# A change to a kernel

A Trainium2 kernel in raw Bass. Each change is traced through the code before it is run; then its result is given, and at the end why.

## The inputs

From the reference program:

~~~python
kernel_name = 'mk_vit_tower_d1_tok_img1024_r4_361add'
~~~

The reference program's inputs, by name, type and shape:

~~~text
x: float32 [16, 1, 1024, 256]
L0_tok_W1: float32 [256, 128]
L0_tok_b1: float32 [128]
L0_tok_W2: float32 [128, 1]
L0_tok_b2: float32 [1]
L0_attn_W_k: float32 [256, 256]
L0_attn_W_v: float32 [256, 256]
L0_attn_W_q: float32 [256, 256]
L0_ffn_W1: float32 [8, 1024, 256]
L0_ffn_b1: float32 [8, 1024]
L0_ffn_W2: float32 [8, 256, 1024]
L0_ffn_b2: float32 [8, 256]
~~~

## The kernel

This version passes the check below.

~~~python
import concourse.bass as bass
from concourse import mybir
from contextlib import ExitStack
STEPS, BATCH, DIM = 16, 1024, 256
HIDDEN = 128
BLOCKS, BLK = 32, 8
GROUPS, INTER = 8, 1024
LN_EPS, NORM_EPS = 1e-5, 1e-6
P = 128
KT = DIM // P
SLOTS = STEPS * BATCH // P
LANES = BATCH // P
PER_GROUP = SLOTS // GROUPS
QUAD = 4
PLANE = BLOCKS * BLK
STATE = BLK * PLANE
HALF = STATE // 2
OT = INTER // P
L_XT = 25
L_TOK = 23
L_XW = 14
L_SOFT = 17
L_LN1 = 11
L_KEY = 9
L_SUM = 6
L_SEED = 5
L_NORM = 4
L_INV = 3
L_RET = 2
L_DEL = 1
L_UPD = 0
L_QRY = -1
L_OUT = -2
L_STAT2 = -3
L_LN2 = -6
L_FFN = -8
L_WC = 6
WC_PLAN = {0: ("product", 0, 0), 1: ("product", 0, 1), 2: ("transpose", 0, None),
           4: ("product", 1, 0), 5: ("product", 1, 1), 6: ("transpose", 1, None)}
FIRST_TURN, LAST_TURN = -L_XT, SLOTS - 1 - L_FFN
LOOP_FROM = 11
LOOP_TURNS = 16
LOOP_COUNT = (SLOTS - L_XT - LOOP_FROM) // LOOP_TURNS
LOOP_TO = LOOP_FROM + LOOP_COUNT * LOOP_TURNS
def vit_tower_kernel(nc, x_rows, x_cols, tok_w1, tok_b1, tok_w2, tok_b2, w_k, w_q, w_v,
                     ffn_w1, ffn_w2, ffn_b2, out):
    f32 = mybir.dt.float32
    i32 = mybir.dt.int32
    ALU = mybir.AluOpType
    ACT = mybir.ActivationFunctionType
    AX = mybir.AxisListType
    ctx = ExitStack()
    with ctx:
        def sb(name, shape, dt=f32):
            return ctx.enter_context(nc.sbuf_tensor(name, shape, dt))
        def pb(name, shape):
            return ctx.enter_context(nc.psum_tensor(name, shape, f32))
        def sem(name):
            return ctx.enter_context(nc.semaphore(name))
        state = sb("state", [P, LANES, STATE])
        ret_prod = sb("ret_prod", [P, STATE])
        out_prod = sb("out_prod", [P, STATE])
        xt_in = sb("xt_in", [P, 2, QUAD, KT, P])
        x_in = sb("x_in", [P, 2, QUAD, DIM])
        xw = sb("xw", [P, 16, DIM])
        xn = sb("xn", [P, 2, DIM])
        xnT = sb("xnT", [P, 16, KT, P])
        key = sb("key", [P, 8, DIM])
        key_sq = sb("key_sq", [P, 8, DIM])
        nkey = sb("nkey", [P, 4, DIM])
        deltaT = sb("deltaT", [P, 2, KT, P])
        silu = sb("silu", [P, 2, DIM])
        outT = sb("outT", [P, 2, KT, P])
        h2 = sb("h2", [P, 8, DIM])
        xn2 = sb("xn2", [P, 2, DIM])
        xn2T = sb("xn2T", [P, 2, KT, P])
        th = sb("th", [P, QUAD, P])
        w1g = sb("w1g", [P, OT, DIM + 1])
        w2g = sb("w2g", [P, OT, DIM])
        b2g = sb("b2g", [P, KT])
        wcT_half = sb("wcT_half", [P, DIM])
        wc_next = sb("wc_next", [P, KT, DIM])
        bc_next = sb("bc_next", [P, DIM])
        bc_col = sb("bc_col", [P, KT])
        wc = sb("wc", [P, KT, DIM])
        bc = sb("bc", [P, DIM])
        wk_s = sb("wk_s", [P, KT, DIM])
        wq_s = sb("wq_s", [P, KT, DIM])
        wv_s = sb("wv_s", [P, KT, DIM])
        tw1 = sb("tw1", [P, KT, HIDDEN])
        tb1 = sb("tb1", [P, 1])
        tw2 = sb("tw2", [P, 1])
        tb2 = sb("tb2", [P, 1])
        ident = sb("ident", [P, P])
        eul = sb("eul", [P, QUAD])
        mone = sb("mone", [P, QUAD])
        mhalf = sb("mhalf", [P, QUAD])
        energy = sb("energy", [P, 2, QUAD])
        sm = sb("sm", [P, 3, QUAD])
        weight = sb("weight", [P, 2, QUAD])
        sum1 = sb("sum1", [P, 2])
        dev = sb("dev", [P, DIM])
        nmean1 = sb("nmean1", [P, 2, QUAD])
        dev_sq1 = sb("dev_sq1", [P, 2, QUAD])
        sum2 = sb("sum2", [P, 2])
        nmean2 = sb("nmean2", [P, 2, QUAD])
        dev_sq2 = sb("dev_sq2", [P, 2, QUAD])
        ve1 = sb("ve1", [P, QUAD])
        ve2 = sb("ve2", [P, QUAD])
        rstd1 = sb("rstd1", [P, 2, QUAD])
        rstd2 = sb("rstd2", [P, 2, QUAD])
        shift1 = sb("shift1", [P, 2, QUAD])
        shift2 = sb("shift2", [P, 2, QUAD])
        QB = QUAD * BLOCKS
        sumsq = sb("sumsq", [P, 2, QB])
        root = sb("root", [P, 2, QB])
        nt = sb("nt", [P, 4, QB])
        nnorm = sb("nnorm", [P, QB])
        nrecip = sb("nrecip", [P, 2, QB])
        warm = sb("warm", [P, 1])
        upd = pb("upd", [P, STATE])
        del_b = pb("del_b", [P, 512])
        qry_b = pb("qry_b", [P, 512])
        rec_b = pb("rec_b", [P, 512])
        frt_b = pb("frt_b", [P, 512])
        setup_in = sem("setup_in")
        ident_ok = sem("ident_ok")
        warm_ok = sem("warm_ok")
        xt_loaded = [sem("xt_loaded0"), sem("xt_loaded1")]
        x_loaded = [sem("x_loaded0"), sem("x_loaded1")]
        group_in = sem("group_in")
        stored = [sem(f"stored{i}") for i in range(4)]
        tok_ready = sem("tok_ready")
        th_ready = sem("th_ready")
        en_ready = sem("en_ready")
        e_ready = sem("e_ready")
        sm_step = sem("sm_step")
        xw_ready = sem("xw_ready")
        nmean1_ok = sem("nmean1_ok")
        stat1_ok = sem("stat1_ok")
        ln1_step = sem("ln1_step")
        xn_ready = sem("xn_ready")
        tr_ready = sem("tr_ready")
        xnT_ready = sem("xnT_ready")
        xn2T_ready = sem("xn2T_ready")
        key_b_ready = sem("key_b_ready")
        key_ready = sem("key_ready")
        ksq_ready = sem("ksq_ready")
        sumsq_ok = sem("sumsq_ok")
        seed_sh = sem("seed_sh")
        seed_ok = sem("seed_ok")
        newt = sem("newt")
        NEWT = 9
        nnorm_ok = sem("nnorm_ok")
        nrec_ok = sem("nrec_ok")
        nkey_ok = sem("nkey_ok")
        ret_done = sem("ret_done")
        dT_ready = sem("dT_ready")
        dT_out = sem("dT_out")
        del_ready = sem("del_ready")
        outer_done = sem("outer_done")
        sum_done = sem("sum_done")
        state_new = sem("state_new")
        qry_ready = sem("qry_ready")
        outp_done = sem("outp_done")
        sqT_ready = sem("sqT_ready")
        silu_ready = sem("silu_ready")
        outT_ready = sem("outT_ready")
        ik_ready = sem("ik_ready")
        h2_ready = sem("h2_ready")
        sum2_ok = sem("sum2_ok")
        nmean2_ok = sem("nmean2_ok")
        stat2_ok = sem("stat2_ok")
        ln2_step = sem("ln2_step")
        xn2_ready = sem("xn2_ready")
        y_ready = sem("y_ready")
        biased = sem("biased")
        part_b_ready = sem("part_b_ready")
        part_ready = sem("part_ready")
        PARTS, PARTS_OUT = len(WC_PLAN), len(WC_PLAN) + 2 * KT
        wc_ready = sem("wc_ready")
        bc_ready = sem("bc_ready")
        gp_past = sem("gp_past")
        block = ctx.enter_context(nc.Block())
        SETUP_DMAS = 8
        class Turn:
            def __init__(self, it, n):
                self.it, self.n, self.static = it, n, isinstance(it, int)
            def has(self, lead):
                return not self.static or 0 <= self.n + lead < SLOTS
            def slot(self, lead):
                return self.n + lead
            def wait(self, eng, s, lead, per=1, part=None, start=0):
                c = per * (self.n + lead - start) + (per if part is None else part)
                if self.static:
                    c = min(c, per * (SLOTS - start))
                self._wait(eng, s, per * 16, c)
            def quad(self, lead):
                n = self.n + lead
                return n // QUAD if n % QUAD == 0 and self.has(lead) else None
            def wait_quad(self, eng, s, q, per, part):
                c = per * q + part
                self._wait(eng, s, per * 4, c)
            def _wait(self, eng, s, per_turn, c):
                assert self.static or c > 0
                if c > 0 or not self.static:
                    eng.wait_ge(s, per_turn * self.it + c)
        def first_step(t, lead):
            return t.static and t.slot(lead) < LANES
        def early(t):
            return t.static and t.n < -L_UPD
        def scorer_bank(t):
            return upd[:, t.n % 2 * 512:(t.n % 2 + 1) * 512] if early(t) else frt_b[:]
        def key_bank(t):
            return qry_b if early(t) else frt_b
        def quads_over(n):
            return min(max((n + L_TOK) // QUAD, 0), SLOTS // QUAD)
        def parts_out(n):
            g, at = (n + L_WC) // PER_GROUP, (n + L_WC) % PER_GROUP
            done = sum(1 + (plan[2] != 0) for p, plan in WC_PLAN.items() if p <= at)
            return min(max(PARTS_OUT * g + done, 0), PARTS_OUT * GROUPS)
        def part_of(t):
            g, at = (t.n + L_WC) // PER_GROUP, (t.n + L_WC) % PER_GROUP
            if at not in WC_PLAN or (t.static and not 0 <= g < GROUPS):
                return g, 0, None
            return g, sum(p < at for p in WC_PLAN), WC_PLAN[at]
        def run(eng, turn):
            for n in range(FIRST_TURN, LOOP_FROM):
                turn(Turn(0, n))
            with eng.Fori(0, LOOP_COUNT) as it:
                for n in range(LOOP_FROM, LOOP_FROM + LOOP_TURNS):
                    turn(Turn(it, n))
            for n in range(LOOP_TO, LAST_TURN + 1):
                turn(Turn(0, n))
        def planes(ap):
            return ap.rearrange("p (j n i) -> p j n i", n=BLOCKS, i=BLK)
        @block.sync
        def _(sp):
            sp.dma_start(tw1[:], tok_w1).then_inc(setup_in, 16)
            sp.dma_start(tb1[:], tok_b1).then_inc(setup_in, 16)
            sp.dma_start(tw2[:], tok_w2).then_inc(setup_in, 16)
            sp.dma_start(tb2[:], tok_b2.broadcast_to([P, 1])).then_inc(setup_in, 16)
            def load_group(g):
                sp.dma_start(w1g[:], ffn_w1[g]).then_inc(group_in, 16)
                sp.dma_start(w2g[:], ffn_w2[g]).then_inc(group_in, 16)
                sp.dma_start(b2g[:], ffn_b2[g]).then_inc(group_in, 16)
            def turn(t):
                q = t.quad(L_XT)
                if q is not None:
                    t.wait(sp, tok_ready, L_XT - QUAD - 1)
                    sp.dma_start(xt_in[:, q % 2], x_cols[4 * t.it + q]).then_inc(xt_loaded[q % 2], 16)
                if t.n == FIRST_TURN:
                    sp.dma_start(wk_s[:], w_k).then_inc(setup_in, 16)
                    sp.dma_start(wq_s[:], w_q).then_inc(setup_in, 16)
                    sp.dma_start(wv_s[:], w_v).then_inc(setup_in, 16)
                    load_group(0)
                q = t.quad(L_XW + QUAD)
                if q is not None:
                    t.wait(sp, xw_ready, L_XW - 1)
                    sp.dma_start(x_in[:, q % 2], x_rows[4 * t.it + q]).then_inc(x_loaded[q % 2], 16)
                if t.n % PER_GROUP == 3 and 0 <= t.n // PER_GROUP < GROUPS - 1:
                    g = t.n // PER_GROUP + 1
                    sp.wait_ge(part_ready, PARTS_OUT * (t.it + g))
                    load_group(t.it + g)
                if t.has(L_FFN):
                    s = t.slot(L_FFN)
                    t.wait(sp, biased, L_FFN)
                    sp.dma_start(out[16 * t.it + s], h2[:, s % 8]).then_inc(stored[s % 4], 16)
            run(sp, turn)
            for i in range(4):
                sp.wait_ge(stored[i], 16 * SLOTS // 4)
        @block.gpsimd
        def _(gp):
            nc.gpsimd.memset(ident[:], 0.0).then_inc(ident_ok, 1)
            gp.wait_ge(ident_ok, 1)
            nc.gpsimd.affine_select(out=ident[:], in_=ident[:], compare_op=ALU.not_equal, fill=1.0, base=0,
                                    pattern=[[-1, P]], channel_multiplier=1).then_inc(ident_ok, 1)
            nc.gpsimd.memset(eul[:], 2.718281828459045).then_inc(ident_ok, 1)
            nc.gpsimd.memset(mone[:], -1.0).then_inc(ident_ok, 1)
            nc.gpsimd.memset(mhalf[:], -0.5).then_inc(ident_ok, 1)
            gp.wait_ge(ident_ok, 5)
            def layer_norm(t, q, lead, stat_ok, used, step, ve, dev_sq, nmean, rstd, shift):
                t.wait(gp, stat_ok, lead + QUAD - 1)
                t.wait(gp, used, lead - QUAD - 1)
                gp.sem_inc(gp_past, 1)
                b = q % 2
                nc.gpsimd.tensor_scalar(ve[:], dev_sq[:, b], 1.0 / DIM, LN_EPS, ALU.mult, ALU.add).then_inc(step, 1)
                t.wait_quad(gp, step, q, 3, 1)
                nc.gpsimd.tensor_tensor(rstd[:, b], ve[:], mhalf[:], ALU.pow).then_inc(step, 1)
                t.wait_quad(gp, step, q, 3, 2)
                nc.gpsimd.tensor_tensor(shift[:, b], nmean[:, b], rstd[:, b], ALU.mult).then_inc(step, 1)
            def square_sums(t, q):
                t.wait(gp, ksq_ready, L_SUM + QUAD - 1)
                sq = key_sq[:, (q % 2) * QUAD:(q % 2 + 1) * QUAD]
                for i, width in enumerate((DIM // 2, DIM // 4)):
                    nc.gpsimd.tensor_tensor(sq[:, :, 0:width], sq[:, :, 0:width], sq[:, :, width:2 * width],
                                            ALU.add).then_inc(sumsq_ok, 1)
                    t.wait_quad(gp, sumsq_ok, q, 3, i + 1)
                nc.gpsimd.tensor_tensor(sumsq[:, q % 2].rearrange("p (s n) -> p s n", n=BLOCKS), sq[:, :, 0:BLOCKS],
                                        sq[:, :, BLOCKS:2 * BLOCKS], ALU.add).then_inc(sumsq_ok, 1)
            def softmax(t, q):
                t.wait_quad(gp, e_ready, q, 1, 1)
                t.wait(gp, xw_ready, L_SOFT - QUAD - 1)
                b = q % 2
                nc.gpsimd.tensor_tensor(sm[:, 0], energy[:, b], energy[:, b], ALU.subtract).then_inc(sm_step, 1)
                t.wait_quad(gp, sm_step, q, 4, 1)
                nc.gpsimd.tensor_tensor(sm[:, 1], eul[:], sm[:, 0], ALU.pow).then_inc(sm_step, 1)
                t.wait_quad(gp, sm_step, q, 4, 2)
                nc.gpsimd.tensor_tensor(sm[:, 2], sm[:, 1], mone[:], ALU.pow).then_inc(sm_step, 1)
                t.wait_quad(gp, sm_step, q, 4, 3)
                nc.gpsimd.tensor_tensor(weight[:, b], sm[:, 1], sm[:, 2], ALU.mult).then_inc(sm_step, 1)
            def key_norm(t, q):
                b = q % 2
                s = sumsq[:, b]
                k = [0]
                tt, ts = nc.gpsimd.tensor_tensor, nc.gpsimd.tensor_scalar
                def step(op, dst, *args):
                    if op is ts:
                        gp.sem_inc(gp_past, 1)
                    op(dst, *args).then_inc(newt, 1)
                    k[0] += 1
                    if k[0] < NEWT:
                        t.wait_quad(gp, newt, q, NEWT, k[0])
                t.wait_quad(gp, seed_ok, q, 2, 2)
                t.wait_quad(gp, nrec_ok, q - 1, 1, 1)
                step(tt, nt[:, 1], nt[:, 2], s, ALU.mult)
                step(ts, nt[:, 2], nt[:, 1], 0.375, -1.25, ALU.mult, ALU.add)
                step(tt, nt[:, 3], nt[:, 2], nt[:, 1], ALU.mult)
                step(ts, nt[:, 2], nt[:, 3], 1.0, 1.875, ALU.mult, ALU.add)
                step(tt, root[:, 1], root[:, 0], nt[:, 2], ALU.mult)
                step(tt, nt[:, 1], root[:, 1], s, ALU.mult)
                step(tt, nt[:, 2], nt[:, 1], root[:, 1], ALU.mult)
                step(ts, nt[:, 3], nt[:, 2], 0.5, -1.5, ALU.mult, ALU.add)
                step(tt, nt[:, 0], nt[:, 3], nt[:, 1], ALU.mult)
                assert k[0] == NEWT
            def turn(t):
                if t.has(L_RET):
                    m = t.slot(L_RET)
                    q = m // QUAD
                    t.wait_quad(gp, nrec_ok, q, 1, 1)
                    t.wait(gp, key_ready, L_RET)
                    t.wait(gp, outer_done, L_RET - 4)
                    nc.gpsimd.tensor_tensor(
                        nkey[:, m % 4].rearrange("p (j n) -> p j n", n=BLOCKS),
                        key[:, m % 8].rearrange("p (j n) -> p j n", n=BLOCKS),
                        nrecip[:, q % 2, (m % QUAD) * BLOCKS:(m % QUAD + 1) * BLOCKS].unsqueeze(1)
                        .broadcast_to([P, BLK, BLOCKS]), ALU.mult).then_inc(nkey_ok, 1)
                if t.has(L_RET) and not first_step(t, L_RET):
                    t.wait(gp, nkey_ok, L_RET)
                    t.wait(gp, dT_ready, L_RET - 1)
                    for half in range(2):
                        t.wait(gp, state_new, L_RET - LANES, per=2, part=half + 1)
                        lo = half * HALF
                        nk = nkey[:, m % 4, half * P:(half + 1) * P]
                        nc.gpsimd.tensor_tensor(
                            ret_prod[:, lo:lo + HALF].rearrange("p (c i) -> p c i", i=BLK),
                            state[:, m % LANES, lo:lo + HALF].rearrange("p (c i) -> p c i", i=BLK),
                            nk.unsqueeze(2).broadcast_to([P, P, BLK]), ALU.mult).then_inc(ret_done, 1)
                if t.has(L_FFN):
                    s = t.slot(L_FFN)
                    if s % PER_GROUP == 0:
                        gp.wait_ge(bc_ready, t.it + s // PER_GROUP + 1)
                    t.wait(gp, y_ready, L_FFN)
                    nc.gpsimd.tensor_tensor(h2[:, s % 8], h2[:, s % 8], bc[:], ALU.add).then_inc(biased, 1)
                q = t.quad(L_NORM)
                if q is not None:
                    key_norm(t, q)
                q = t.quad(L_SOFT)
                if q is not None:
                    softmax(t, q)
                q = t.quad(L_LN1)
                if q is not None:
                    layer_norm(t, q, L_LN1, stat1_ok, xn_ready, ln1_step, ve1, dev_sq1, nmean1, rstd1, shift1)
                q = t.quad(L_LN2)
                if q is not None:
                    layer_norm(t, q, L_LN2, stat2_ok, xn2_ready, ln2_step, ve2, dev_sq2, nmean2, rstd2, shift2)
                q = t.quad(L_SUM)
                if q is not None:
                    square_sums(t, q)
            run(gp, turn)
        @block.tensor
        def _(pe):
            mm = nc.tensor.matmul
            def tr(dst, src, start=False, stop=False):
                return mm(dst, src, ident[:], start=start, stop=stop, is_transpose=True, skip_group_check=True)
            def plane_sums(prod, dst, done, t, lead, start, from_slot=0):
                for j in range(BLK):
                    if j % (BLK // 2) == 0:
                        t.wait(pe, done, lead, per=2, part=j // (BLK // 2) + 1, start=from_slot)
                    for h in range(KT):
                        col = j * PLANE + h * P
                        last = tr(dst[:, h * P:(h + 1) * P], prod[:, col:col + P],
                                  start=start and j == 0 and h == 0, stop=(j == BLK - 1))
                return last
            def scorer_read(t, back):
                t.wait(pe, th_ready, L_TOK - back)
                if not t.has(L_TOK - back):
                    pe.wait_ge(e_ready, quads_over(t.n - back))
                    pe.wait_ge(part_ready, parts_out(t.n - back))
            def turn(t):
                if t.has(L_OUT):
                    t.wait(pe, dT_out, L_DEL - 1)
                    plane_sums(out_prod, rec_b, outp_done, t, L_OUT, start=True).then_inc(sqT_ready, 1)
                if t.has(L_KEY) or t.has(L_FFN):
                    if early(t):
                        t.wait(pe, xnT_ready, L_KEY - 1)
                    else:
                        t.wait(pe, ksq_ready, L_KEY - 1)
                    if not t.has(L_KEY - 1):
                        t.wait(pe, xn2T_ready, L_FFN - 1)
                        scorer_read(t, 1)
                    if t.has(L_KEY):
                        s = t.slot(L_KEY)
                        t.wait(pe, xn_ready, L_KEY)
                        for k in range(KT):
                            last = tr(frt_b[:, k * P:(k + 1) * P], xn[:, s % 2, k * P:(k + 1) * P],
                                      start=(k == 0), stop=True)
                    if t.has(L_FFN):
                        s = t.slot(L_FFN)
                        t.wait(pe, xn2_ready, L_FFN)
                        for k in range(KT):
                            last = tr(frt_b[:, DIM + k * P:DIM + (k + 1) * P], xn2[:, s % 2, k * P:(k + 1) * P],
                                      start=(k == 0 and not t.has(L_KEY)), stop=True)
                    last.then_inc(tr_ready, 1)
                if t.has(L_QRY):
                    s = t.slot(L_QRY)
                    t.wait(pe, outp_done, L_QRY - 1, per=2)
                    for k in range(KT):
                        last = mm(qry_b[:, 0:DIM], xnT[:, s % 16, k, :], wq_s[:, k, :], start=(k == 0),
                                  stop=(k == KT - 1))
                    last.then_inc(qry_ready, 1)
                if t.has(L_OUT) or t.has(L_FFN):
                    t.wait(pe, outer_done, L_UPD)
                    if t.has(L_OUT):
                        s = t.slot(L_OUT)
                        t.wait(pe, outT_ready, L_OUT)
                        for h in range(KT):
                            last = tr(del_b[:, h * P:(h + 1) * P], outT[:, s % 2, h, :], start=(h == 0), stop=True)
                    if t.has(L_FFN):
                        s = t.slot(L_FFN)
                        if not t.has(L_DEL - 1):
                            t.wait(pe, h2_ready, L_OUT - 1)
                            t.wait(pe, y_ready, L_FFN - 1)
                        t.wait(pe, xn2T_ready, L_FFN)
                        if s % PER_GROUP == 0:
                            pe.wait_ge(wc_ready, t.it + s // PER_GROUP + 1)
                        for k in range(KT):
                            last = mm(del_b[:, DIM:2 * DIM], xn2T[:, s % 2, k, :], wc[:, k, :],
                                      start=(k == 0 and not t.has(L_OUT)), stop=(k == KT - 1), skip_group_check=True)
                    last.then_inc(ik_ready, 1)
                g, part, plan = part_of(t)
                q = t.n + L_TOK - QUAD
                quad_over = q % QUAD == 0 and t.has(L_TOK - QUAD)
                opened = False
                if quad_over or t.has(L_TOK) or plan:
                    if t.n == -L_TOK:
                        pe.wait_ge(setup_in, 16 * 7)
                        pe.wait_ge(ident_ok, 2)
                    if early(t):
                        scorer_read(t, 2)
                    else:
                        t.wait(pe, xnT_ready, L_KEY)
                        t.wait(pe, xn2T_ready, L_FFN)
                bank = scorer_bank(t)
                if plan:
                    kind, h, c = plan
                    if part == 0:
                        pe.wait_ge(group_in, 48 * (t.it + g + 1))
                    if kind == "product":
                        for o in range(OT):
                            last = mm(bank[:, DIM:DIM + P + c], w2g[:, o, h * P:(h + 1) * P],
                                      w1g[:, o, c * P:(c + 1) * P + c], start=(o == 0), stop=(o == OT - 1),
                                      skip_group_check=True)
                    else:
                        assert not quad_over
                        pe.wait_ge(part_ready, PARTS_OUT * (t.it + g) + (h + 1) * PARTS_OUT // KT - 2)
                        for k in range(KT):
                            last = tr(bank[:, DIM + k * P:DIM + (k + 1) * P], wcT_half[:, k * P:(k + 1) * P],
                                      start=(k == 0), stop=True)
                        last = tr(bank[:, P:2 * P], bc_col[:, h:h + 1].broadcast_to([P, P]), stop=True)
                    opened = True
                    last.then_inc(part_b_ready, 1)
                if quad_over:
                    pe.wait_ge(th_ready, 16 * t.it + q + QUAD)
                    for i in range(QUAD):
                        last = mm(bank[:, P + i:P + i + 1], th[:, i, :], tw2[:],
                                  start=(i == 0 and not opened), stop=True, skip_group_check=True)
                    opened = True
                    last.then_inc(en_ready, 1)
                if t.has(L_TOK):
                    s = t.slot(L_TOK)
                    if s % QUAD == 0:
                        pe.wait_ge(xt_loaded[s // QUAD % 2], 32 * t.it + 16 * (s // QUAD // 2 + 1))
                    for k in range(KT):
                        last = mm(bank[:, 0:P], tw1[:, k, :], xt_in[:, s // QUAD % 2, s % QUAD, k, :],
                                  start=(k == 0 and not opened), stop=(k == KT - 1), skip_group_check=True)
                    last.then_inc(tok_ready, 1)
                if t.has(L_DEL):
                    s = t.slot(L_DEL)
                    t.wait(pe, outT_ready, L_OUT)
                    for h in range(KT):
                        for k in range(KT):
                            last = mm(rec_b[:, h * P:(h + 1) * P], wv_s[:, k, h * P:(h + 1) * P], xnT[:, s % 16, k, :],
                               start=(h == 0 and k == 0), stop=(first_step(t, L_DEL) and k == KT - 1),
                               skip_group_check=True)
                    if not first_step(t, L_DEL):
                        last = plane_sums(ret_prod, rec_b, ret_done, t, L_DEL, start=False, from_slot=LANES)
                    last.then_inc(dT_ready, 1)
                if t.has(L_KEY):
                    s = t.slot(L_KEY)
                    t.wait(pe, xnT_ready, L_KEY)
                    t.wait(pe, xn2T_ready, L_FFN)
                    if early(t):
                        t.wait(pe, ksq_ready, L_KEY - 1)
                    else:
                        scorer_read(t, 0)
                    for k in range(KT):
                        last = mm(key_bank(t)[:, 0:DIM], xnT[:, s % 16, k, :], wk_s[:, k, :], start=(k == 0),
                                  stop=(k == KT - 1))
                    last.then_inc(key_b_ready, 1)
                if t.has(L_DEL):
                    s = t.slot(L_DEL)
                    t.wait(pe, dT_out, L_DEL)
                    t.wait(pe, outer_done, L_DEL - 1)
                    t.wait(pe, h2_ready, L_OUT)
                    t.wait(pe, y_ready, L_FFN)
                    for h in range(KT):
                        last = tr(del_b[:, h * P:(h + 1) * P], deltaT[:, s % 2, h, :], start=(h == 0), stop=True)
                    last.then_inc(del_ready, 1)
            run(pe, turn)
        @block.scalar
        def _(act):
            fn = nc.scalar.activation
            act.wait_ge(ident_ok, 2)
            fn(warm[:], ident[:, 0:1], ACT.Silu).then_inc(warm_ok, 1)
            def normalise(t):
                if t.has(L_KEY):
                    s = t.slot(L_KEY)
                    qp = s // QUAD % 2
                    t.wait_quad(act, ln1_step, s // QUAD, 3, 3)
                    fn(xn[:, s % 2], xw[:, s % 16], ACT.Identity, scale=rstd1[:, qp, s % QUAD:s % QUAD + 1],
                       bias=shift1[:, qp, s % QUAD:s % QUAD + 1]).then_inc(xn_ready, 1)
                if t.has(L_FFN):
                    s = t.slot(L_FFN)
                    qp = s // QUAD % 2
                    t.wait_quad(act, ln2_step, s // QUAD, 3, 3)
                    fn(xn2[:, s % 2], h2[:, s % 8], ACT.Identity, scale=rstd2[:, qp, s % QUAD:s % QUAD + 1],
                       bias=shift2[:, qp, s % QUAD:s % QUAD + 1]).then_inc(xn2_ready, 1)
            def scorer(t):
                g, part, plan = part_of(t)
                q = t.n + L_TOK - QUAD
                quad_over = q % QUAD == 0 and t.has(L_TOK - QUAD)
                if plan or quad_over or t.has(L_TOK):
                    if t.n == -L_TOK:
                        act.wait_ge(setup_in, 16 * 7)
                    if plan:
                        act.wait_ge(part_b_ready, PARTS * (t.it + g) + part + 1)
                    if quad_over:
                        act.wait_ge(en_ready, 4 * t.it + q // QUAD + 1)
                    t.wait(act, tok_ready, L_TOK)
                bank = scorer_bank(t)
                if plan:
                    kind, h, c = plan
                    if part == 0 and (not t.static or g > 0):
                        act.wait_ge(wc_ready, t.it + g)
                    if kind == "product":
                        fn(wcT_half[:, c * P:(c + 1) * P], bank[:, DIM:DIM + P], ACT.Copy).then_inc(part_ready, 1)
                        if c == 1:
                            fn(bc_col[:, h:h + 1], bank[:, DIM + P:DIM + P + 1], ACT.Identity,
                               bias=b2g[:, h:h + 1]).then_inc(part_ready, 1)
                    else:
                        fn(wc_next[:, :, h * P:(h + 1) * P],
                           bank[:, DIM:2 * DIM].rearrange("p (k c) -> p k c", k=KT), ACT.Copy).then_inc(part_ready, 1)
                        if h == 0 and (not t.static or g > 0):
                            act.wait_ge(bc_ready, t.it + g)
                        fn(bc_next[:, h * P:(h + 1) * P], bank[:, P:2 * P], ACT.Copy).then_inc(part_ready, 1)
                if quad_over:
                    t.wait_quad(act, sm_step, q // QUAD - 2, 4, 4)
                    fn(energy[:, q // QUAD % 2], bank[:, P:P + QUAD], ACT.Identity, bias=tb2[:]).then_inc(e_ready, 1)
                if t.has(L_TOK):
                    s = t.slot(L_TOK)
                    fn(th[:, s % QUAD], bank[:, 0:P], ACT.Tanh, bias=tb1[:]).then_inc(th_ready, 1)
            def turn(t):
                if not early(t):
                    normalise(t)
                if t.has(L_FFN) and t.slot(L_FFN) % PER_GROUP == 0:
                    g = t.slot(L_FFN) // PER_GROUP
                    act.wait_ge(part_ready, PARTS_OUT * (t.it + g + 1))
                    t.wait(act, y_ready, L_FFN - 1)
                    fn(wc[:], wc_next[:], ACT.Copy).then_inc(wc_ready, 1)
                if t.has(L_OUT):
                    s = t.slot(L_OUT)
                    t.wait(act, sqT_ready, L_OUT)
                    fn(silu[:, s % 2], rec_b[:, 0:DIM], ACT.Silu).then_inc(silu_ready, 1)
                if t.has(L_KEY) or t.has(L_FFN):
                    act.wait_ge(tr_ready, 16 * t.it + t.n + L_KEY + 1)
                    if t.has(L_FFN):
                        s = t.slot(L_FFN)
                        fn(xn2T[:, s % 2].rearrange("p k b -> p (k b)"), frt_b[:, DIM:2 * DIM],
                           ACT.Copy).then_inc(xn2T_ready, 1)
                    if t.has(L_KEY):
                        s = t.slot(L_KEY)
                        t.wait(act, qry_ready, L_KEY - 16)
                        fn(xnT[:, s % 16].rearrange("p k b -> p (k b)"), frt_b[:, 0:DIM],
                           ACT.Copy).then_inc(xnT_ready, 1)
                if t.has(L_STAT2):
                    s = t.slot(L_STAT2)
                    qp, i = s // QUAD % 2, s % QUAD
                    if i == 0:
                        t.wait_quad(act, ln2_step, s // QUAD - 2, 3, 3)
                    t.wait(act, h2_ready, L_STAT2)
                    t.wait(act, stat1_ok, L_XW - 1)
                    t.wait(act, stat2_ok, L_STAT2 - 1)
                    fn(dev[:], h2[:, s % 8], ACT.Copy, accum_out=sum2[:, s % 2:s % 2 + 1]).then_inc(sum2_ok, 1)
                    t.wait(act, sum2_ok, L_STAT2)
                    fn(nmean2[:, qp, i:i + 1], sum2[:, s % 2:s % 2 + 1], ACT.Copy,
                       scale=-1.0 / DIM).then_inc(nmean2_ok, 1)
                    t.wait(act, nmean2_ok, L_STAT2)
                    fn(dev[:], h2[:, s % 8], ACT.Square, bias=nmean2[:, qp, i:i + 1],
                       accum_out=dev_sq2[:, qp, i:i + 1]).then_inc(stat2_ok, 1)
                for half in range(2):
                    if half == 1:
                        scorer(t)
                    if t.has(L_UPD):
                        s = t.slot(L_UPD)
                        lo = half * HALF
                        if first_step(t, L_UPD):
                            t.wait(act, outer_done, L_UPD)
                            fn(state[:, s % LANES, lo:lo + HALF], upd[:, lo:lo + HALF], ACT.Tanh,
                               scale=-1.0).then_inc(state_new, 1)
                        else:
                            t.wait(act, sum_done, L_UPD, per=2, part=half + 1, start=LANES)
                            fn(state[:, s % LANES, lo:lo + HALF], upd[:, lo:lo + HALF],
                               ACT.Tanh).then_inc(state_new, 1)
                if t.has(L_XW):
                    s = t.slot(L_XW)
                    qp, i = s // QUAD % 2, s % QUAD
                    if i == 0:
                        act.wait_ge(x_loaded[qp], 32 * t.it + 16 * (s // QUAD // 2 + 1))
                        t.wait_quad(act, sm_step, s // QUAD, 4, 4)
                        t.wait_quad(act, ln1_step, s // QUAD - 2, 3, 3)
                    t.wait(act, h2_ready, L_XW - 16)
                    fn(xw[:, s % 16], x_in[:, qp, i], ACT.Copy, scale=weight[:, qp, i:i + 1],
                       accum_out=sum1[:, s % 2:s % 2 + 1]).then_inc(xw_ready, 1)
                    t.wait(act, xw_ready, L_XW)
                    fn(nmean1[:, qp, i:i + 1], sum1[:, s % 2:s % 2 + 1], ACT.Copy,
                       scale=-1.0 / DIM).then_inc(nmean1_ok, 1)
                if t.has(L_DEL):
                    s = t.slot(L_DEL)
                    t.wait(act, dT_ready, L_DEL)
                    fn(deltaT[:, s % 2].rearrange("p h b -> p (h b)"), rec_b[:, 0:DIM], ACT.Copy).then_inc(dT_out, 1)
                if t.has(L_XW):
                    s = t.slot(L_XW)
                    qp, i = s // QUAD % 2, s % QUAD
                    t.wait(act, nmean1_ok, L_XW)
                    t.wait(act, stat1_ok, L_XW - 1)
                    t.wait(act, stat2_ok, L_STAT2)
                    fn(dev[:], xw[:, s % 16], ACT.Square, bias=nmean1[:, qp, i:i + 1],
                       accum_out=dev_sq1[:, qp, i:i + 1]).then_inc(stat1_ok, 1)
                if t.static and early(Turn(0, t.n + 1)):
                    normalise(Turn(0, t.n + 1))
                if t.has(L_KEY):
                    s = t.slot(L_KEY)
                    t.wait(act, key_b_ready, L_KEY)
                    t.wait(act, nkey_ok, L_KEY - 8)
                    bank = key_bank(t)
                    fn(key[:, s % 8], bank[:, 0:DIM], ACT.Copy).then_inc(key_ready, 1)
                    if s % QUAD == 0:
                        t.wait_quad(act, sumsq_ok, s // QUAD - 2, 3, 3)
                    fn(key_sq[:, s % 8], bank[:, 0:DIM], ACT.Square).then_inc(ksq_ready, 1)
                if t.has(L_FFN) and t.slot(L_FFN) % PER_GROUP == 0:
                    t.wait(act, biased, L_FFN - 1)
                    fn(bc[:], bc_next[:], ACT.Copy).then_inc(bc_ready, 1)
            run(act, turn)
        @block.vector
        def _(dve):
            tt = nc.vector.tensor_tensor
            def turn(t):
                if t.has(L_UPD):
                    s = t.slot(L_UPD)
                    t.wait(dve, nkey_ok, L_UPD)
                    t.wait(dve, del_ready, L_UPD)
                    nk = nkey[:, s % 4].rearrange("p (j n) -> p j n", n=BLOCKS)
                    delta = del_b[:, 0:DIM].rearrange("p (n i) -> p n i", i=BLK)
                    t.wait(dve, state_new, L_UPD - 1, per=2)
                    tt(planes(upd[:]), delta.unsqueeze(1).broadcast_to([P, BLK, BLOCKS, BLK]),
                       nk.unsqueeze(3).broadcast_to([P, BLK, BLOCKS, BLK]), ALU.mult).then_inc(outer_done, 1)
                if t.has(L_OUT):
                    s = t.slot(L_OUT)
                    t.wait(dve, silu_ready, L_OUT)
                    tt(outT[:, s % 2].rearrange("p h b -> p (h b)"), rec_b[:, 0:DIM], silu[:, s % 2],
                       ALU.mult).then_inc(outT_ready, 1)
                if t.has(L_UPD):
                    s = t.slot(L_UPD)
                    for half in range(0 if first_step(t, L_UPD) else 2):
                        lo = half * HALF
                        t.wait(dve, outer_done, L_UPD)
                        tt(upd[:, lo:lo + HALF], state[:, s % LANES, lo:lo + HALF], upd[:, lo:lo + HALF],
                           ALU.subtract).then_inc(sum_done, 1)
                if t.has(L_OUT) or t.has(L_FFN):
                    dve.wait_ge(ik_ready, 16 * t.it + t.n + L_OUT + 1)
                if t.has(L_OUT):
                    s = t.slot(L_OUT)
                    t.wait_quad(dve, stored[s % 4], (s - 8) // 4, 16, 16)
                    tt(h2[:, s % 8], del_b[:, 0:DIM], xw[:, s % 16], ALU.add).then_inc(h2_ready, 1)
                if t.has(L_FFN):
                    s = t.slot(L_FFN)
                    tt(h2[:, s % 8], del_b[:, DIM:2 * DIM], h2[:, s % 8], ALU.add).then_inc(y_ready, 1)
                if t.has(L_QRY):
                    s = t.slot(L_QRY)
                    t.wait(dve, qry_ready, L_QRY)
                    t.wait(dve, sqT_ready, L_QRY - 1)
                    for half in range(2):
                        lo = half * HALF
                        t.wait(dve, state_new, L_QRY, per=2, part=half + 1)
                        tt(out_prod[:, lo:lo + HALF].rearrange("p (c i) -> p c i", i=BLK),
                           state[:, s % LANES, lo:lo + HALF].rearrange("p (c i) -> p c i", i=BLK),
                           qry_b[:, half * P:(half + 1) * P].unsqueeze(2).broadcast_to([P, P, BLK]),
                           ALU.mult).then_inc(outp_done, 1)
                q = t.quad(L_INV)
                if q is not None:
                    t.wait_quad(dve, newt, q, NEWT, NEWT)
                    t.wait(dve, nkey_ok, L_INV - QUAD - 1)
                    nc.vector.tensor_scalar(nnorm[:], nt[:, 0], 1.0, -NORM_EPS, ALU.mult, ALU.add).then_inc(nnorm_ok, 1)
                    t.wait_quad(dve, nnorm_ok, q, 1, 1)
                    nc.vector.reciprocal(nrecip[:, q % 2], nnorm[:]).then_inc(nrec_ok, 1)
                q = t.quad(L_SEED)
                if q is not None:
                    t.wait_quad(dve, sumsq_ok, q, 3, 3)
                    t.wait_quad(dve, newt, q - 1, NEWT, NEWT)
                    nc.vector.tensor_scalar(nt[:, 3].bitcast(i32), sumsq[:, q % 2].bitcast(i32), 1, None,
                                            ALU.logical_shift_right).then_inc(seed_sh, 1)
                    t.wait_quad(dve, seed_sh, q, 1, 1)
                    nc.vector.tensor_scalar(root[:, 0].bitcast(i32), nt[:, 3].bitcast(i32), -1.0, float(0x5f3759df),
                                            ALU.mult, ALU.add).then_inc(seed_ok, 1)
                    t.wait_quad(dve, seed_ok, q, 2, 1)
                    tt(nt[:, 2], root[:, 0], root[:, 0], ALU.mult).then_inc(seed_ok, 1)
            run(dve, turn)
def kernel(x, L0_tok_W1, L0_tok_b1, L0_tok_W2, L0_tok_b2, L0_attn_W_k, L0_attn_W_v, L0_attn_W_q,
           L0_ffn_W1, L0_ffn_b1, L0_ffn_W2, L0_ffn_b2):
    import numpy as np
    import concourse.bacc as bacc
    from concourse import mybir
    from concourse.bass_utils import run_bass_kernel_spmd
    rows = np.asarray(x).reshape(SLOTS, P, DIM)
    x_rows = rows.reshape(SLOTS // QUAD, QUAD, P, DIM).transpose(0, 2, 1, 3)
    x_cols = rows.reshape(SLOTS // QUAD, QUAD, P, KT, P).transpose(0, 4, 1, 3, 2)
    def jn(w):
        return np.asarray(w).reshape(BLOCKS, BLK, KT, P).transpose(3, 2, 1, 0).reshape(P, KT, DIM)
    arrays = {
        "x_rows": x_rows,
        "x_cols": x_cols,
        "tok_w1": np.asarray(L0_tok_W1).reshape(KT, P, HIDDEN).transpose(1, 0, 2),
        "tok_b1": np.asarray(L0_tok_b1).reshape(P, 1),
        "tok_w2": np.asarray(L0_tok_W2),
        "tok_b2": np.asarray(L0_tok_b2).reshape(1, 1),
        "w_k": jn(L0_attn_W_k),
        "w_q": jn(L0_attn_W_q),
        "w_v": np.asarray(L0_attn_W_v).reshape(DIM, KT, P).transpose(2, 1, 0),
        "ffn_w1": np.concatenate([np.asarray(L0_ffn_W1).reshape(GROUPS, P, OT, DIM),
                                  np.asarray(L0_ffn_b1).reshape(GROUPS, P, OT, 1)], axis=3),
        "ffn_w2": np.asarray(L0_ffn_W2).transpose(0, 2, 1).reshape(GROUPS, P, OT, DIM),
        "ffn_b2": np.asarray(L0_ffn_b2).reshape(GROUPS, KT, P).transpose(0, 2, 1),
    }
    arrays = {name: np.ascontiguousarray(a) for name, a in arrays.items()}
    nc = bacc.Bacc("TRN2", target_bir_lowering=False, num_devices=1)
    args = [nc.dram_tensor(name, a.shape, mybir.dt.float32, kind="ExternalInput").ap() for name, a in arrays.items()]
    out = nc.dram_tensor("out", (SLOTS, P, DIM), mybir.dt.float32, kind="ExternalOutput").ap()
    by_name = dict(zip(arrays, args))
    vit_tower_kernel(nc, out=out, **by_name)
    r = run_bass_kernel_spmd(nc, [arrays], core_ids=[0])
    return r.results[0]["out"].reshape(STEPS, BATCH, DIM)
~~~

## The check

Each version is built for the chip and then run in the instruction-level simulator with its race detector on. The run must end, and the outputs must be finite and agree with the reference within bounds. A version can fail by a data race, a semaphore race, a deadlock, NaN or inf, wrong values, a read of memory that it has not written, or a refusal by the build. The simulator fills memory that was never written with NaN and refuses most reads of bytes that still belong to an earlier tile.

## Change 1, to the kernel above

~~~diff
--- before.py
+++ after.py
@@ -619,7 +619,7 @@
                     fn(dev[:], h2[:, s % 8], ACT.Square, bias=nmean2[:, qp, i:i + 1],
                        accum_out=dev_sq2[:, qp, i:i + 1]).then_inc(stat2_ok, 1)
                 for half in range(2):
-                    if half == 1:
+                    if half == 1 and not early(t):
                         scorer(t)
                     if t.has(L_UPD):
                         s = t.slot(L_UPD)
@@ -659,6 +659,8 @@
                        accum_out=dev_sq1[:, qp, i:i + 1]).then_inc(stat1_ok, 1)
                 if t.static and early(Turn(0, t.n + 1)):
                     normalise(Turn(0, t.n + 1))
+                if early(t):
+                    scorer(t)
                 if t.has(L_KEY):
                     s = t.slot(L_KEY)
                     t.wait(act, key_b_ready, L_KEY)
@@ -682,6 +684,8 @@
                     t.wait(dve, del_ready, L_UPD)
                     nk = nkey[:, s % 4].rearrange("p (j n) -> p j n", n=BLOCKS)
                     delta = del_b[:, 0:DIM].rearrange("p (n i) -> p n i", i=BLK)
+                    if t.static and t.n == -L_UPD:
+                        t.wait(dve, th_ready, L_TOK - 1)
                     t.wait(dve, state_new, L_UPD - 1, per=2)
                     tt(planes(upd[:]), delta.unsqueeze(1).broadcast_to([P, BLK, BLOCKS, BLK]),
                        nk.unsqueeze(3).broadcast_to([P, BLK, BLOCKS, BLK]), ALU.mult).then_inc(outer_done, 1)
~~~

### Trace

1. Hunk by hunk.
   - Hunk 1: `if half == 1 and not early(t)` stops the ACT `scorer(t)` call between the state halves when `t.n < 0` and static.
   - Hunk 2: for those early turns, `scorer(t)` runs after the xw, deltaT, stat1 and `normalise(n+1)` work and before the key copies. It touches upd banks 0/1, `th`, `energy`, `wcT_half`, `bc_col`, `wc_next`, `bc_next`, and increments `th_ready`, `e_ready`, `part_ready`.
   - Hunk 3: DVE at n = 0 gains a wait on `th_ready` before the first outer product into all of upd.

2. Coverage of calls. Turns -25..-1 are early and call scorer once, at the new place. Turn 0 onward, including loop turns where `t.static` is False, calls it at half 1. None is lost or doubled. Each semaphore keeps its increment order, since ACT still issues turn by turn.

3. Which order did the old place give for upd? Before, scorer(-1) preceded the deltaT copy of turn -1 on ACT. `dT_out` then led to PE's `t.wait(pe, dT_out, L_DEL)`, `del_ready`, and DVE's write of upd. Now deltaT comes first, so that chain no longer covers scorer(-1), which reads `upd[:, 512:1024]` (-1 % 2 = 1). The new wait is c = 0 + 22 + 1 = 23. Token slots 0..22 are counted; turn -1 handles slot -1+23 = 22. The tanh for `th` is the last operation in scorer, after the product copies of plan 5 (`("product", 1, 1)`). The Trainium skill's TensorE page states ACT is strict FIFO, so the 23rd increment covers the earlier reads too. Bank 0 of turn -2 is covered by count 22. PE's writes of turn -1 are covered because ACT waited on `tok_ready` and `part_b_ready`.

4. Can DVE's new wait lock? scorer(-1) needs `tok_ready` slot 22 and `part_b_ready` 5, both from PE turn -1 ahead of PE's DEL work. Those PE lines wait on scorer(-3) through `scorer_read(t, 2)`. Nothing there needs DVE turn 0.

5. Early PE bank reuse. PE turn n writes bank n%2 after `th_ready` for slot n+21, scorer(n-2). With scorer later in ACT's turn, this wait is only met later; it still covers every ACT read of that bank. First trip n = -23 has no slot for back=2, and counts 0 are harmless. Middle trip n = -11 waits for slot 10, count 11, from turn -13.

6. Cycle between ACT and PE inside one turn? What now precedes scorer(n) on ACT: xw (`sm_step`), deltaT at n = -1 (`dT_ready`), stat1, normalise(n+1). PE's DEL product in turn -1 is `first_step`, needs no `ret_prod`, and follows the scorer matmuls, which wait only on scorer(-3). So deltaT gets its data without scorer(-1).

7. Quad-over turns: PE turn n waits `th_ready` for q+4, scorer(n-1). ACT turn n-1 before scorer needs tr_ready(n-1), and no PE turn n result. `th[0]` is overwritten in turn n only after ACT's `en_ready` wait. Closed.

8. Cycle through Pool? normalise(n+1) uses quad (n+10)//4, made in Pool turn at most n-1, from stat1 of that turn, now ahead of scorer. Softmax of quad q is Pool turn 4q-17, energy is ACT turn 4q-19, xw needs it at 4q-14. Pool's softmax also needs `xw_ready` slot n+12, ACT turn n-2. Pool's square sums wait on ksq of the same turn, whose scorer needs only PE and an older `sm_step`. No ring forms.

9. Weight parts: turns -6 and -5 give `part_ready` 1 and 3; PE at -4 waits 0+5-2 = 3. Turn -4 gives 5, -2 gives 6, -1 gives 8; PE at turn 0 waits 10-2 = 8, met by scorer(-1). ACT rewrites `wcT_half` at -2 only after `part_b_ready` 4, past PE's transpose.

10. Boundary -1 to 0. Turn 0 scorer uses frt_b. PE's turn 0 transposes wait ksq slot 8, after scorer(-1) as before, so that is reachable. Key of turn -1 stays in qry_b; the query product at turn 1 follows the turn 0 ksq wait on PE. ACT's first state half waits `outer_done`, reached by step 4.

11. The riskiest new access is DVE's first outer product over upd bank 1 against scorer(-1); `t.wait(dve, th_ready, L_TOK - 1)` at count 23 closes it. Values and operands are unchanged. The forecast is that the version passes.

Verdict before the run: it passes the check (chance of passing: 93 in 100).

### Result

The version passed the check.

## Why change 1 passed

A near version failed with a data race:

~~~text
PsumBankConflict: PSUM bank conflict (core 0): DVE WRITE(upd) and the earlier Activation READ(upd) both use PSUM bank 1, partitions 0-31, and nothing orders them: the earlier instruction is Activation instruction #114 and engine DVE is only synchronized with Activation instructions through #110.
Prior Instruction I-7583 : ACT Activation out=[dt.float32@th_set+256:[[512, 128], [1, 128]]] in=[dt.float32@upd_set+512:[[2048, 128], [1, 128]], dt.float32@tb1_set:[[1, 128], [1, 1]], 1, 0] func=ActivationFunctionType.Tanh  update:S[th_ready]++1
[cut]
~~~

From that version to this one (the hunks that bear on the fault; 6 others are left out):

~~~diff
--- before.py
+++ after.py
@@ -696,4 +685,6 @@
                     nk = nkey[:, s % 4].rearrange("p (j n) -> p j n", n=BLOCKS)
                     delta = del_b[:, 0:DIM].rearrange("p (n i) -> p n i", i=BLK)
+                    if t.static and t.n == -L_UPD:
+                        t.wait(dve, th_ready, L_TOK - 1)
                     t.wait(dve, state_new, L_UPD - 1, per=2)
                     tt(planes(upd[:]), delta.unsqueeze(1).broadcast_to([P, BLK, BLOCKS, BLK]),
~~~

The weak place is DVE's first outer product at n = 0. It writes all of `upd`, while ACT's `scorer` of turn -1 reads `upd[:, 512:1024]`.

In the original kernel that `scorer` preceded the `deltaT` copy. `dT_out`, PE's `t.wait(pe, dT_out, L_DEL)` and `del_ready` therefore ordered it before DVE. The change moves `scorer` behind `deltaT`, so that chain stops short. The new `t.wait(dve, th_ready, L_TOK - 1)` waits for 0 + 22 + 1 = 23 tanhs, the last from turn -1. That tanh ends `scorer`, behind both copies out of the same bank.

The near version lacks this wait. Its message names DVE WRITE(upd) against a Tanh reading `upd_set+512`, bank 1. The output `th_set+256` is `th[:, 2]`, and slot 22 % 4 = 2, which fits turn -1. DVE was synchronized through #110 and the read is #114. In ACT order `deltaT`, the stat1 Square, two part copies and the tanh are spaced exactly so; that #110 is `deltaT` is likely. The six other differing hunks are not printed; the note above the diff sets them apart as not bearing on the fault.

The deciding rule, from the message and the PSUM page, is that two engines on one bank and quadrant must be ordered.

On a chip. No chip run of this version is shown, and a pass in the simulator leaves that open.

The trace in hindsight. The forecast was right. Step 3 decided it: it found that the `dT_out` chain no longer covers turn -1 and counted the new wait as 23, covering slot 22. The near version's message confirms the pair, bank 1 and the tanh. The recounts agree: `part_ready` 3 and 8 at PE turns -4 and 0, `part_b_ready` 4 at turn -2, and PE at n = -11 waiting for count 11 from turn -13. The pass settles the deadlock doubts of steps 4, 6, 7 and 8 for the simulated run.

To carry over. When reads of a PSUM bank are moved later on one engine, check which semaphore increment used to follow them and order the next writer. If the moved reads now sit behind it, count the replacement wait to the last moved read.
